# A change to a kernel

A Trainium2 kernel in Tile for eight cores. Each change is traced through the code before it is run; then its result is given, and at the end why.

## The inputs

From the reference program:

~~~python
kernel_name = 'mk_early_fusion_d1_tok_img768_r4_15b259'
~~~

The reference program's inputs, by name, type and shape, before any split over the cores:

~~~text
x: bfloat16 [32, 224, 224, 3]
txt: bfloat16 [32, 77, 192]
L0_tok_W: bfloat16 [192, 768]
L0_tok_b: bfloat16 [192]
L0_tok_cls_token: bfloat16 [1, 1, 192]
L0_tok_pos_embed: bfloat16 [1, 197, 192]
L0_attn_Wq: bfloat16 [192, 192]
L0_attn_bq: bfloat16 [192]
L0_attn_Wk: bfloat16 [192, 192]
L0_attn_bk: bfloat16 [192]
L0_attn_Wv: bfloat16 [192, 192]
L0_attn_bv: bfloat16 [192]
L0_attn_Wo: bfloat16 [192, 192]
L0_attn_bo: bfloat16 [192]
L0_ffn_Wsc: bfloat16 [192, 4]
L0_ffn_bsc: bfloat16 [4]
L0_ffn_W1c: bfloat16 [4, 192, 768]
L0_ffn_b1c: bfloat16 [4, 768]
L0_ffn_W2c: bfloat16 [4, 768, 192]
L0_ffn_b2c: bfloat16 [4, 192]
L0_ffn_Wsu: bfloat16 [192, 4]
L0_ffn_bsu: bfloat16 [4]
L0_ffn_W1u: bfloat16 [4, 192, 768]
L0_ffn_b1u: bfloat16 [4, 768]
L0_ffn_W2u: bfloat16 [4, 768, 192]
L0_ffn_b2u: bfloat16 [4, 192]
~~~

## The kernel

This version passes the check below. Parts that the changes do not touch are left out, as marked.

~~~python
import numpy as np
import ml_dtypes
import concourse.bass as bass
from concourse import mybir
F32 = mybir.dt.float32
BF = mybir.dt.bfloat16
U16 = mybir.dt.uint16
I32 = mybir.dt.int32
ALU = mybir.AluOpType
ACTF = mybir.ActivationFunctionType
AX = mybir.AxisListType
NB = 4
S = 274
NT = NB * S
TT = 9
TW = TT * 128
D = 192
F = 768
CAP = 2192
NS = 1536
def input_shard_spec():
    return {
        "x": (("core_a", "core_b", "hbm"), None, None, None),
        "txt": (("core_a", "core_b", "hbm"), None, None),
    }
def _tables():
    bf = ml_dtypes.bfloat16
    r = np.arange(128)
    h4, half, j = r // 32, (r % 32) // 16, r % 16
    cs = np.zeros((128, 3, S), np.float32)
    s = np.arange(S, dtype=np.float32)
    for g in range(3):
        d = 64 * g + 16 * h4 + j
        inv = (1.0 / (np.float32(10000.0) ** ((d // 2).astype(np.float32) * 2.0 / D))).astype(np.float32)
# ... lines 35 to 40 stand in the diff
        ind[1, S * b] = 1.0
        ind[0, S * b + 1 : S * b + 197] = 1.0
    valid = np.zeros((128, TT), np.float32)
    valid[:] = ((np.arange(TT)[None, :] * 128 + r[:, None]) < NT).astype(np.float32)
    tb = np.zeros((128, 264), np.float32)
    tb[:, 0:128] = r[:, None] < r[None, :]
    tb[:, 128:256] = r[:, None] % 16 == r[None, :] % 16
    tb[:, 256:264] = r[:, None] // 16 == np.arange(8)[None, :]
    tf = np.zeros((128, 192), np.float32)
    tf[:, 0:96] = 16 * np.arange(96)
    tf[:, 96:112] = np.arange(16) - 7.5
    tf[:, 112:121] = 128 * np.arange(9) - 2
    tf[:, 121:133] = np.arange(12)
    tf[:, 133] = r
    tf[:, 134] = r - 64
    tf[:, 136:154] = np.repeat(128 * (np.arange(9) - 9), 2)
    tf[:, 154:163] = (1 - valid) * 1536 - 7.5
# ... lines 58 to 65 stand in the diff
    )
def kernel(tc, ins, outs):
# ... lines 68 to 76 stand in the diff
    tf_d = nc.inline_tensor(tf_np, name="tf_tab")
    with tc.sbuf_pool(name="const", bufs=1) as cp, tc.sbuf_pool(name="work", bufs=3) as wp, tc.psum_pool(
# ... lines 79 to 187 stand in the diff
                    )
                pv = ps[:].rearrange("p w (b h e) -> p e b h w", b=NB, e=2)
                for e in range(2):
                    dst = (
                        XT[:, 2 * th + e, 0:NT]
# ... lines 193 to 227 stand in the diff
                    z[:], lhsT=XT[:, s, 128 * t : 128 * t + 128], rhs=ws[:, s, :], start=(s == 0), stop=False
# ... lines 229 to 390 stand in the diff
        nc.vector.tensor_tensor(
            out=df[:], in0=lg[:, :, 0, :], in1=mx[:, :, 0:1].broadcast_to([128, TT, 4]), op=ALU.subtract
        )
        nc.scalar.activation(out=df[:], in_=df[:], func=ACTF.Exp)
        mxb = mx[:].unsqueeze(3).broadcast_to([128, TT, 2, 4])
        eq = cp.tile([128, TT, 2, 4], F32, name="eq")
        nc.vector.tensor_tensor(out=eq[:], in0=lg[:], in1=mxb, op=ALU.is_equal)
        oh = cp.tile([128, TT, 2, 4], BF, name="oh")
        cm = cp.tile([128, TT, 2], F32, name="cm")
        nc.vector.tensor_copy(out=oh[:, :, :, 0], in_=eq[:, :, :, 0])
        nc.vector.tensor_tensor(out=oh[:, :, :, 1], in0=eq[:, :, :, 1], in1=eq[:, :, :, 0], op=ALU.is_gt)
        nc.vector.tensor_tensor(out=cm[:], in0=eq[:, :, :, 1], in1=eq[:, :, :, 0], op=ALU.max)
        nc.vector.tensor_tensor(out=oh[:, :, :, 2], in0=eq[:, :, :, 2], in1=cm[:], op=ALU.is_gt)
        nc.vector.tensor_tensor(out=cm[:], in0=cm[:], in1=eq[:, :, :, 2], op=ALU.max)
# ... lines 405 to 407 left out
        nc.vector.tensor_tensor(out=oh8, in0=oh8, in1=valid.unsqueeze(2).broadcast_to([128, TT, 8]), op=ALU.mult)
        pc = cp.tile([128, TT], F32, name="pc")
        nc.vector.tensor_reduce(out=pc[:], in_=df[:], axis=AX.X, op=ALU.add)
# ... lines 411 to 413 left out
        nc.vector.tensor_tensor(
            out=v4[:], in0=ohc, in1=pc[:].unsqueeze(1).broadcast_to([128, 4, TT]), op=ALU.mult
# ... lines 416 to 418 left out
        hs = [cp.tile([128, NS, 2], BF, name=f"hs{l}", tag=("tB", "tC")[l], bufs=1) for l in range(2)]
# ... lines 420 to 422 left out
        with tc.collective(replica_groups=[list(range(8))], shared_outs=[every[:]], sems=1) as cc:
            (recv,) = cc.sems
            cc.remote_dma_broadcast_einops(
                every[:], v4[:].rearrange("p e t -> p (e t)"), remote_sem=recv, repeat="R p f -> S p R f"
            )
            tot = cp.tile([128, 8], BF, name="tot")
            with nc.allow_low_precision(reason="counts up to 9 are exact in bf16"):
                nc.vector.tensor_reduce(out=tot[:], in_=oh72.rearrange("p (t x) -> p x t", x=8), axis=AX.X, op=ALU.add)
            pr = m1([128, 80])
            nc.tensor.matmul(pr[:, 0:72], lhsT=tri, rhs=oh72, start=True, stop=False, skip_group_check=True)
            for j in range(1, TT):
                nc.tensor.matmul(
                    pr[:, 8 * j : 72], lhsT=on128[:], rhs=oh72[:, 0 : 72 - 8 * j], start=False, stop=(j == TT - 1),
                    skip_group_check=True,
                )
            nc.tensor.matmul(pr[:, 72:80], lhsT=on128[:], rhs=tot[:], start=True, stop=True, skip_group_check=True)
            kc = cp.tile([128, 8, 9], BF, name="kc")
            nc.vector.tensor_tensor(
                out=kc[:], in0=pr[:, 72:80].unsqueeze(2).broadcast_to([128, 8, 9]),
                in1=k9.unsqueeze(1).broadcast_to([128, 8, 9]), op=ALU.is_gt,
            )
            nb = cp.tile([128, 2, 4], F32, name="nb")
            nc.vector.tensor_reduce(out=nb[:].rearrange("p l e -> p (l e)"), in_=kc[:], axis=AX.X, op=ALU.add)
            nc.vector.tensor_copy(out=st[:, :, 1:4], in_=nb[:, :, 0:3])
            nc.vector.tensor_tensor(out=st[:, :, 2:4], in0=st[:, :, 2:4], in1=nb[:, :, 0:2], op=ALU.add)
            nc.vector.tensor_tensor(out=st[:, :, 3:4], in0=st[:, :, 3:4], in1=nb[:, :, 0:1], op=ALU.add)
            t1 = cp.tile([128, TT, 8], F32, name="t1")
            nc.vector.scalar_tensor_tensor(
                out=t1[:], in0=st[:].rearrange("p l e -> p (l e)").unsqueeze(1).broadcast_to([128, TT, 8]),
                scalar=128.0, in1=pr[:, 0:72].rearrange("p (t x) -> p t x", x=8), op0=ALU.mult, op1=ALU.add,
            )
            nc.vector.tensor_tensor(out=t1[:], in0=t1[:], in1=oh8, op=ALU.mult)
            sl = cp.tile([128, TT, 2], F32, name="sl")
            nc.vector.tensor_reduce(
                out=sl[:], in_=t1[:].rearrange("p t (l e) -> p t l e", l=2), axis=AX.X, op=ALU.add
            )
            nc.vector.tensor_tensor(
                out=sl[:], in0=sl[:], in1=inval.unsqueeze(2).broadcast_to([128, TT, 2]), op=ALU.add
# ... lines 461 to 463 left out
            nc.vector.tensor_scalar(out=hi[:], in0=sl[:], scalar1=RND, scalar2=RND, op0=ALU.add, op1=ALU.subtract)
            lo = cp.tile([128, TT, 2], F32, name="lo")
            nc.vector.tensor_tensor(out=lo[:], in0=sl[:], in1=hi[:], op=ALU.subtract)
            lo18 = lo[:].rearrange("p t l -> p (t l)")
            A = cp.tile([128, 18, 16], BF, name="A")
            nc.vector.tensor_tensor(
                out=A[:], in0=lo18.unsqueeze(2).broadcast_to([128, 18, 16]),
                in1=lo16.unsqueeze(1).broadcast_to([128, 18, 16]), op=ALU.is_equal,
# ... lines 472 to 474 left out
            nc.vector.tensor_tensor(
                out=AA[:, :, 1, :], in0=A[:], in1=tcon.unsqueeze(2).broadcast_to([128, 18, 16]), op=ALU.mult
# ... lines 477 to 480 left out
            for l in range(2):
                nc.vector.tensor_tensor(
                    out=B[l][:], in0=hi[:, :, l : l + 1].broadcast_to([128, TT, 96]),
                    in1=hi96.unsqueeze(1).broadcast_to([128, TT, 96]), op=ALU.is_equal,
                )
                ps = m1([128, 96])
                for t in range(TT):
                    nc.tensor.matmul(
                        ps[0:32, :], lhsT=AA[:, 2 * t + l].rearrange("p a b -> p (a b)"), rhs=B[l][:, t, :],
# ... lines 490 to 493 left out
                ps = m1([128, 96])
# ... lines 495 to 503 left out
                if l == 0:
                    nc.vector.tensor_tensor(
                        out=cj[:], in0=i12.unsqueeze(1).unsqueeze(3).broadcast_to([128, 2, 12, 3]),
                        in1=st[:, :, 1:4].unsqueeze(2).broadcast_to([128, 2, 12, 3]), op=ALU.is_ge,
                    )
                    nc.vector.tensor_reduce(out=ejf[:], in_=cj[:], axis=AX.X, op=ALU.add)
                    nc.vector.tensor_copy(out=eji[:, 0:12], in_=ejf[:, 0, :])
                    nc.vector.tensor_scalar_add(eji[:, 12:24], ejf[:, 1, :], 4.0)
            for l in range(2):
                nc.gpsimd.tensor_scalar(
                    out=YT[l][64:128, 0:NS, 1].rearrange("p (j s) -> p j s", s=128),
                    in0=ejf[64:128, l, :].unsqueeze(2).broadcast_to([64, 12, 128]),
# ... lines 516 to 518 left out
            m8b = m8.unsqueeze(1).broadcast_to([128, 18, 8])
            nc.vector.tensor_tensor(
                out=RL[:, 0], in0=lo18.unsqueeze(2).broadcast_to([128, 18, 8]), in1=m8b, op=ALU.mult
            )
            nc.vector.tensor_tensor(
                out=RL[:, 1], in0=hi[:].rearrange("p t l -> p (t l)").unsqueeze(2).broadcast_to([128, 18, 8]),
                in1=m8b, op=ALU.mult,
            )
            ps = m1([128, 144])
            for k in range(2):
                nc.tensor.matmul(
                    ps[:], lhsT=msel, rhs=RL[:, k].rearrange("p a b -> p (a b)"), start=(k == 0), stop=(k == 1)
                )
            nc.vector.tensor_scalar(
                out=idt[:].rearrange("p t l s -> p (t l s)"), in0=ps[:], scalar1=2.0, scalar2=15.0,
                op0=ALU.mult, op1=ALU.add,
# ... lines 535 to 543 left out
        def bisect(it):
            w = 2.0 ** (-it - 1)
            cmp_ = wp.tile([128, 4, 72], BF, name="cmp_")
            nc.vector.tensor_tensor(
                out=cmp_[:], in0=ev[:], in1=cand[:].unsqueeze(2).broadcast_to([128, 4, 72]), op=ALU.is_ge
            )
            cnt = wp.tile([128, 4], BF, name="cnt")
            with nc.allow_low_precision(reason="counts up to 72 are exact in bf16"):
                nc.vector.tensor_reduce(out=cnt[:], in_=cmp_[:], axis=AX.X, op=ALU.add)
            ps = m1([128, 4])
            nc.tensor.matmul(ps[:], lhsT=on128[:], rhs=cnt[:], start=True, stop=True)
            stp = wp.tile([128, 4], F32, name="stp")
            nc.vector.tensor_scalar(
                out=stp[:], in0=ps[:], scalar1=float(CAP), scalar2=w, op0=ALU.is_ge, op1=ALU.mult
            )
            nc.vector.scalar_tensor_tensor(
                out=cand[:], in0=stp[:], scalar=(-w / 2 if it + 1 < NIT else -w), in1=cand[:], op0=ALU.add, op1=ALU.add
# ... lines 561 to 565 left out
        G = [cp.tile([128, TW, 2], BF, name=f"G{l}", tag=("tG", "tH")[l], bufs=1) for l in range(2)]
        tmp = cp.tile([128, TT, D], F32, name="tmp", tag="tF", bufs=1)
        ga_ = {}
        def stage1(j):
            l, jj = divmod(j, 12)
            p1 = s2([128, 2, 512])
# ... lines 572 to 575 left out
            for m in range(6):
                o = pf[:, 128 * m : 128 * m + 128]
                nc.tensor.matmul(
                    o, lhsT=w1a[:, bass.ds(v, 1), 128 * m : 128 * m + 128].rearrange("p a b -> p (a b)"), rhs=x0,
                    start=True, stop=False, skip_group_check=True,
                )
                nc.tensor.matmul(
                    o, lhsT=w1b[:, bass.ds(v, 1), 128 * m : 128 * m + 128].rearrange("p a b -> p (a b)"), rhs=x1,
                    start=False, stop=True, skip_group_check=True,
                )
            ga = wp.tile([128, 6, 128], BF, name="ga")
            nc.scalar.activation(out=ga[:].rearrange("p a b -> p (a b)"), in_=pf[:, 0:768], func=ACTF.Gelu)
            ga_[j] = ga
        yb_ = {}
        def stage2(j):
            ga = ga_.pop(j)
            Y = m1([128, D])
            for m in range(6):
                nc.tensor.matmul(
                    Y[:], lhsT=ga[:, m, :], rhs=w2[:, bass.ds(ev_regs[j], 1), m, :].rearrange("p a b -> p (a b)"),
                    start=(m == 0), stop=(m == 5),
                )
            yb = wp.tile([128, D], BF, name="yb")
            nc.scalar.copy(out=yb[:], in_=Y[:])
            yb_[j] = yb
        def stage3(j):
# ... lines 602 to 609 stand in the diff
                for q in range(3):
                    nc.gpsimd.indirect_copy(
                        G[l][:, 384 * q : 384 * q + 384, :], YT[l][:],
                        idq[l][:, 24 * q : 24 * q + 24], i_know_this_is_slow=True,
                    )
        idq = []
        for l in range(2):
            q_ = cp.tile([128, 72], U16, name=f"idq{l}")
            nc.vector.tensor_copy(out=q_[:].rearrange("p (t s) -> p t s", s=8), in_=idt[:, :, l, :])
            idq.append(q_)
        def back(l, t):
            z = m1([128, D])
            nc.tensor.matmul(
                z[:], lhsT=G[l][0:68, 128 * t : 128 * t + 128, 1], rhs=b2[0:68, l, :], start=True, stop=False,
# ... lines 624 to 630 stand in the diff
        for j in range(26):
            if j < 24:
                stage1(j)
            if 1 <= j < 25:
                stage2(j - 1)
            if j >= 2:
                stage3(j - 2)
            if j < NIT:
                bisect(j)
            if 16 <= j < 25:
                z = back(0, j - 16)
                nc.vector.tensor_tensor(out=tmp[:, j - 16, :], in0=z[:], in1=h[:, j - 16, :], op=ALU.add)
        dl = cp.tile([128, 4, TT], F32, name="dl")
        nc.vector.tensor_tensor(
            out=dl[:], in0=v4[:], in1=cand[:].unsqueeze(2).broadcast_to([128, 4, TT]), op=ALU.is_lt
        )
        nc.vector.tensor_tensor(out=dl[:], in0=dl[:], in1=ohc, op=ALU.mult)
        dr = cp.tile([128, TT], F32, name="dr")
        nc.vector.tensor_reduce(out=dr[:], in_=dl[:].rearrange("p e t -> p t e"), axis=AX.X, op=ALU.add)
        mine = cp.tile([128, TT, D], BF, name="mine")
        gath = cp.tile([128, 8, TT, D], BF, name="gath", tag="tA", bufs=1)
        for t in range(TT):
            z = back(1, t)
            nc.vector.scalar_tensor_tensor(
                out=mine[:, t, :], in0=z[:], scalar=dr[:, t : t + 1], in1=tmp[:, t, :], op0=ALU.mult, op1=ALU.add
            )
        ov = out[:, :, :].rearrange("b s d -> (b s) d").rearrange("(r n) d -> n r d", r=8)
        with tc.collective(replica_groups=[list(range(8))], shared_outs=[gath[:]], sems=3) as cc:
            for q in range(3):
                cc.remote_dma_broadcast_einops(
                    gath[:, :, 3 * q : 3 * q + 3, :], mine[:, 3 * q : 3 * q + 3, :], remote_sem=cc.sems[q],
                    repeat="R p t f -> S p R t f",
                )
            for q in range(3):
                cc.wait_inc(cc.sems[q], 16, acquire=[gath[:, :, 3 * q : 3 * q + 3, :]])
                for t in range(3 * q, 3 * q + 3):
                    n = min(128, NT - 128 * t)
                    eng = nc.sync if t % 2 else nc.scalar
                    eng.dma_start(out=ov[128 * t : 128 * t + n, :, :], in_=gath[0:n, :, t, :])
~~~

## The check

Each version is built for the chip and then run in the instruction-level simulator with its race detector on. The run must end, and the outputs must be finite and agree with the reference within bounds. A version can fail by a data race, a semaphore race, a deadlock, NaN or inf, wrong values, a read of memory that it has not written, or a refusal by the build. The simulator fills memory that was never written with NaN and refuses most reads of bytes that still belong to an earlier tile. Tile gives a tile its slot at its first write; tiles of one tag take their slots in the order in which the code first writes them, while other ready work may be reordered; a deadlock over slots is found when the kernel is built.

## Change 1, to the kernel above

~~~diff
--- before.py
+++ after.py
@@ -35,6 +35,7 @@
         ang = s[None, :] * inv[:, None]
         sgn = np.where(d % 2 == 0, -1.0, 1.0)[:, None]
         cs[:, g, :] = np.where(half[:, None] == 0, np.cos(ang), sgn * np.sin(ang))
+    ident = np.eye(128, dtype=np.float32)
     dup = ((r[:, None] // 32 == r[None, :] // 32) & (r[:, None] % 16 == r[None, :] % 16)).astype(np.float32)
     ind = np.zeros((2, TW), np.float32)
     for b in range(NB):
@@ -58,8 +59,7 @@
     tf[:, 163:172] = valid
     return (
         cs.astype(bf),
-        dup.astype(bf),
-        np.eye(128, dtype=np.float32).astype(bf),
+        np.concatenate([ident, dup], 1).astype(bf),
         ind.astype(bf),
         tb.astype(bf),
         tf,
@@ -68,9 +68,8 @@
     nc = tc.nc
     out = outs[0]
     I = {k: v[tuple(slice(None) for _ in v.shape)] for k, v in ins.items()}
-    cs_np, dup_np, id_np, ind_np, tb_np, tf_np = _tables()
+    cs_np, id_np, ind_np, tb_np, tf_np = _tables()
     cs_d = nc.inline_tensor(cs_np, name="cs_tab")
-    dup_d = nc.inline_tensor(dup_np, name="dup_tab")
     id_d = nc.inline_tensor(id_np, name="id_tab")
     ind_d = nc.inline_tensor(ind_np, name="ind_tab")
     tb_d = nc.inline_tensor(tb_np, name="tb_tab")
@@ -79,109 +78,112 @@
         name="ps", bufs=1
     ) as pp:
         def m1(shape, dt=F32):
-            return pp.tile(shape, dt, tag="m1", bufs=4, name="m1")
-        def s2(shape):
-            return pp.tile(shape, F32, tag="s2", bufs=2, name="s2")
+            return pp.tile(shape, dt, tag="m1", bufs=2, name="m1")
+        def s2(shape, dt=F32):
+            return pp.tile(shape, dt, tag="s2", bufs=2, name="s2")
+        def ol(nm):
+            return pp.tile([128, S], F32, tag=nm, bufs=1, name=nm)
         xr = cp.tile([112, 8, 672], BF, name="xr", tag="tB", bufs=1)
         xv = I["x"].rearrange("b (h e i) w c -> (b h e) i (w c)", e=2, i=8)
-        for q in range(2):
-            nc.sync.dma_start(out=xr[:, :, 336 * q : 336 * q + 336], in_=xv[:, :, 336 * q : 336 * q + 336])
-        ident = cp.tile([128, 128], BF, name="ident")
-        nc.scalar.dma_start(out=ident[:], in_=id_d[:, :])
-        wt0 = cp.tile([128, F], BF, name="wt0")
-        wt1 = cp.tile([64, F], BF, name="wt1")
-        nc.scalar.dma_start(out=wt0[:], in_=I["L0_tok_W"][0:128, :])
-        nc.scalar.dma_start(out=wt1[:], in_=I["L0_tok_W"][128:192, :])
+        idd = cp.tile([128, 256], BF, name="idd")
+        ident, dup = idd[:, 0:128], idd[:, 128:256]
+        wt = cp.tile([128, 2, F], BF, name="wt")
+        wqk = cp.tile([128, 2, 2, D], BF, name="wqk")
+        wv = cp.tile([128, 2, D], BF, name="wv")
+        cs = cp.tile([128, 3, S], BF, name="cs")
         hb = nc.dram_tensor("hb_scratch", [NT, D], BF)
         hbv = hb[:, :].rearrange("(b s) d -> b s d", b=NB)
+        add = cp.tile([128, TT, D], BF, name="add", tag="tG", bufs=1)
+        ind = cp.tile([128, TW], BF, name="ind", tag="tH", bufs=1)
+        bc = cp.tile([128, D], BF, name="bc")
+        wos = cp.tile([128, 3, D], BF, name="wos")
+        nc.sync.dma_start(out=xr[:, 0:4, :], in_=xv[:, 0:4, :])
+        nc.sync.dma_start(out=xr[:, 4:8, :], in_=xv[:, 4:8, :])
+        nc.scalar.dma_start(out=idd[:], in_=id_d[:, :])
+        nc.scalar.dma_start(out=wt[:, 0, :], in_=I["L0_tok_W"][0:128, :])
+        nc.scalar.dma_start(out=wt[0:64, 1, :], in_=I["L0_tok_W"][128:192, :])
         nc.gpsimd.dma_start(out=hbv[:, 0:197, :], in_=I["L0_tok_pos_embed"][0:1, :, :].broadcast_to([NB, 197, D]))
         nc.gpsimd.dma_start(out=hbv[:, 197:S, :], in_=I["txt"])
-        ind = cp.tile([128, TW], BF, name="ind", tag="tH", bufs=1)
-        nc.gpsimd.memset(ind[:], 0.0)
+        for qk, nm in enumerate("qk"):
+            w = I["L0_attn_W" + nm]
+            nc.scalar.dma_start(out=wqk[:, 0, qk, :], in_=w[0:128, :])
+            nc.sync.dma_start(out=wqk[0:64, 1, qk, :], in_=w[128:192, :])
+            nc.sync.dma_start(
+                out=wqk[64:65, 1, qk, :], in_=I["L0_attn_b" + nm].rearrange("(o d) -> o d", o=1)
+            )
+        dm = cp.tile([128, 8], F32, name="dm")
+        nc.vector.memset(dm[:], 0.0)
+        nc.scalar.activation(out=dm[:], in_=dm[:], func=ACTF.Exp)
+        nc.vector.memset(ind[:], 0.0)
+        nc.vector.memset(bc[:], 0.0)
+        nc.vector.memset(add[:, 8, :], 0.0)
         nc.sync.dma_start(out=ind[0:2, :], in_=ind_d[:, :])
-        bc = cp.tile([128, D], BF, name="bc")
-        nc.gpsimd.memset(bc[:], 0.0)
         nc.sync.dma_start(out=bc[0:1, :], in_=I["L0_tok_b"].rearrange("(o d) -> o d", o=1))
         nc.sync.dma_start(out=bc[1:2, :], in_=I["L0_tok_cls_token"][0, :, :])
-        add = cp.tile([128, TT, D], BF, name="add", tag="tG", bufs=1)
-        nc.gpsimd.memset(add[:, 8, :], 0.0)
         nc.sync.dma_start(out=add[:, 0:8, :], in_=hb[0:1024, :].rearrange("(t p) d -> p t d", p=128))
         nc.sync.dma_start(out=add[0:72, 8, :], in_=hb[1024:1096, :])
-        cs = cp.tile([128, 3, S], BF, name="cs")
-        nc.scalar.dma_start(out=cs[:], in_=cs_d[:, :, :])
-        dup = cp.tile([128, 128], BF, name="dup")
-        nc.scalar.dma_start(out=dup[:], in_=dup_d[:, :])
-        def load_w(nm, bname):
-            a = cp.tile([128, D], BF, name=nm + "_a")
-            b = cp.tile([65, D], BF, name=nm + "_b")
-            w = I["L0_attn_" + nm]
-            nc.scalar.dma_start(out=a[:], in_=w[0:128, :])
-            nc.scalar.dma_start(out=b[0:64, :], in_=w[128:192, :])
-            nc.scalar.dma_start(out=b[64:65, :], in_=I["L0_attn_" + bname].rearrange("(o d) -> o d", o=1))
-            return a, b
-        def strips(nm, src):
-            res = []
-            for k, t in enumerate(src):
-                P = t.shape[0]
-                o = cp.tile([P, 3, 4, 2, 16], BF, name=f"{nm}_s{k}")
-                for g in range(3):
-                    sv = t[:, 64 * g : 64 * g + 64].rearrange("p (h j) -> p h j", h=4)
-                    nc.gpsimd.tensor_copy(out=o[:, g, :, 0, :], in_=sv)
-                    sp = t[:, 64 * g : 64 * g + 64].rearrange("p (h i two) -> p h i two", h=4, two=2)
-                    op = o[:, g, :, 1, :].rearrange("p h (i two) -> p h i two", two=2)
-                    nc.gpsimd.tensor_copy(out=op[:, :, :, 0], in_=sp[:, :, :, 1])
-                    nc.gpsimd.tensor_copy(out=op[:, :, :, 1], in_=sp[:, :, :, 0])
-                res.append(o)
-            return res
-        wqs = strips("wq", load_w("Wq", "bq"))
-        wks = strips("wk", load_w("Wk", "bk"))
-        wv = load_w("Wv", "bv")
-        wos = cp.tile([128, 3, D], BF, name="wos")
-        nc.gpsimd.memset(wos[:], 0.0)
+        nc.scalar.dma_start(out=wv[:, 0, :], in_=I["L0_attn_Wv"][0:128, :])
+        nc.sync.dma_start(out=wv[0:64, 1, :], in_=I["L0_attn_Wv"][128:192, :])
+        nc.sync.dma_start(out=wv[64:65, 1, :], in_=I["L0_attn_bv"].rearrange("(o d) -> o d", o=1))
+        nc.sync.dma_start(out=cs[:], in_=cs_d[:, :, :])
+        XT = cp.tile([128, 6, TW], BF, name="XT", tag="tA", bufs=1)
+        nc.gpsimd.memset(XT[:, :, NT:TW], 0.0)
+        XTb = XT[:, :, 0:NT].rearrange("p s (b f) -> p s b f", b=NB)
+        nc.gpsimd.memset(XTb[:, :, :, 197:S], 0.0)
+        nc.gpsimd.memset(XTb[:, :, :, 0:1], 0.0)
+        mhalf = cp.tile([128, 1], F32, name="mhalf")
+        nc.gpsimd.memset(mhalf[:], -0.5)
+        rk = cp.tile([128, 3, NB, 384], BF, name="rk", tag="tE", bufs=1)
+        nc.gpsimd.memset(rk[:, :, :, S:384], 0.0)
+        vt = cp.tile([128, NB, 3, 208], BF, name="vt", tag="tD", bufs=1)
+        nc.vector.memset(vt[:, :, 2, :], 0.0)
+        nc.vector.memset(vt[:, :, :, 192:208], 1.0)
+        on32 = cp.tile([128, 32], BF, name="on32")
+        nc.vector.memset(on32[:], 1.0)
+        aT = cp.tile([128, 3, TW], BF, name="aT")
+        nc.vector.memset(aT[:, :, NT:TW], 0.0)
+        nc.vector.memset(wos[:], 0.0)
         for h4 in range(4):
-            nc.scalar.dma_start(
+            nc.sync.dma_start(
                 out=wos[32 * h4 : 32 * h4 + 16, :, :],
                 in_=I["L0_attn_Wo"].rearrange("(g h j) d -> h j g d", g=3, h=4)[h4],
             )
-        nc.scalar.dma_start(out=wos[16:17, 0, :], in_=I["L0_attn_bo"].rearrange("(o d) -> o d", o=1))
-        XT = cp.tile([128, 6, TW], BF, name="XT", tag="tA", bufs=1)
-        nc.gpsimd.memset(XT[:, :, NT:TW], 0.0)
-        for s in range(6):
-            XTb = XT[:, s, 0:NT].rearrange("p (b f) -> p b f", b=NB)
-            nc.gpsimd.memset(XTb[:, :, 0:1], 0.0)
-            nc.gpsimd.memset(XTb[:, :, 197:S], 0.0)
-        wtp = []
-        for nm, t in (("0", wt0), ("1", wt1)):
-            P = t.shape[0]
-            o = cp.tile([P, 16, 48], BF, name="wtp" + nm)
+        nc.sync.dma_start(out=wos[112:113, 2, :], in_=I["L0_attn_bo"].rearrange("(o d) -> o d", o=1))
+        NR = 3
+        nrs = []
+        for i in range(NR):
+            n_ = cp.tile([128, 256], BF, name=f"nr{i}")
+            nc.vector.memset(n_[:, 192:256], 0.0)
+            nc.vector.memset(n_[:, 192:193], 1.0)
+            nrs.append(n_)
+        wtp = cp.tile([128, 2, 16, 48], BF, name="wtp")
+        wtq = cp.tile([128, 2, 3, 16, 16], BF, name="wtq")
+        for k, P in ((0, 128), (1, 64)):
             for c in range(3):
-                nc.gpsimd.tensor_copy(
-                    out=o[:].rearrange("p i (j c) -> p i j c", c=3)[:, :, :, c],
-                    in_=t[:, 256 * c : 256 * c + 256].rearrange("p (i j) -> p i j", i=16),
-                )
-            o2 = cp.tile([P, 3, 16, 16], BF, name="wtq" + nm)
-            nc.gpsimd.tensor_copy(out=o2[:], in_=o[:].rearrange("p i (t u) -> p t i u", t=3))
-            wtp.append(o2)
+                nc.vector.tensor_copy(
+                    out=wtp[0:P, k].rearrange("p i (j c) -> p i j c", c=3)[:, :, :, c],
+                    in_=wt[0:P, k, 256 * c : 256 * c + 256].rearrange("p (i j) -> p i j", i=16),
+                )
+            nc.scalar.copy(out=wtq[0:P, k], in_=wtp[0:P, k].rearrange("p i (t u) -> p t i u", t=3))
         ws = cp.tile([128, 6, D], BF, name="ws")
         for th in range(3):
             ps = m1([128, 2, D], BF)
             for e in range(2):
-                nc.tensor.transpose(
-                    ps[:, e, 0:128], wtp[0][:, th, 8 * e : 8 * e + 8, :].rearrange("p i u -> p (i u)"), ident[:]
-                )
-                nc.tensor.transpose(
-                    ps[:, e, 128:192], wtp[1][:, th, 8 * e : 8 * e + 8, :].rearrange("p i u -> p (i u)"), ident[0:64, 0:64]
-                )
-            nc.vector.tensor_copy(out=ws[:, 2 * th : 2 * th + 2, :], in_=ps[:])
+                for k, P in ((0, 128), (1, 64)):
+                    nc.tensor.transpose(
+                        ps[:, e, 128 * k : 128 * k + P],
+                        wtq[0:P, k, th, 8 * e : 8 * e + 8, :].rearrange("p i u -> p (i u)"),
+                        ident[0:P, 0:P],
+                    )
+            nc.scalar.copy(out=ws[:, 2 * th : 2 * th + 2, :], in_=ps[:])
         xq = cp.tile([112, 14, 3, 8, 16], BF, name="xq", tag="tC", bufs=1)
-        k = 0
-        for hf in range(2):
-            for th in range(3):
-                (nc.vector if th < 2 else nc.gpsimd).tensor_copy(
-                    out=xq[:, 7 * hf : 7 * hf + 7, th],
-                    in_=xr[:].rearrange("p i (w t u) -> p t w i u", t=3, u=16)[:, th, 7 * hf : 7 * hf + 7],
-                )
-                ps = m1([128, 7, 112], BF)
+        xrv = xr[:].rearrange("p i (w t u) -> p t w i u", t=3, u=16)
+        for th in range(3):
+            nc.vector.tensor_copy(out=xq[:, 0:7, th], in_=xrv[:, th, 0:7])
+            nc.gpsimd.tensor_copy(out=xq[:, 7:14, th], in_=xrv[:, th, 7:14])
+        for th in range(3):
+            for hf in range(2):
+                ps = s2([128, 7, 112], BF)
                 for w in range(7):
                     nc.tensor.transpose(
                         ps[:, w, :], xq[:, 7 * hf + w, th].rearrange("p i u -> p (i u)"), ident[0:112, 0:112]
@@ -193,35 +195,45 @@
                         .rearrange("p (b f) -> p b f", b=NB)[:, :, 1:197]
                         .rearrange("p b (h w) -> p b h w", w=14)[:, :, :, 7 * hf : 7 * hf + 7]
                     )
-                    if k % 2:
+                    if e:
                         nc.scalar.copy(out=dst, in_=pv[:, e])
                     else:
                         nc.vector.tensor_copy(out=dst, in_=pv[:, e])
-                    k += 1
+        sqk = cp.tile([128, 2, 2, 12, 2, 16], BF, name="sqk")
+        for kk, P in ((0, 128), (1, 65)):
+            sv = wqk[0:P, kk].rearrange("p q (h j) -> p q h j", j=16)
+            nc.vector.tensor_copy(out=sqk[0:P, kk, :, :, 0, :], in_=sv)
+            for qk in range(2):
+                sp_ = wqk[0:P, kk, qk].rearrange("p (h i two) -> p h i two", h=12, two=2)
+                op_ = sqk[0:P, kk, qk, :, 1, :].rearrange("p h (i two) -> p h i two", two=2)
+                nc.vector.tensor_copy(out=op_[:, :, :, 0], in_=sp_[:, :, :, 1])
+                nc.vector.tensor_copy(out=op_[:, :, :, 1], in_=sp_[:, :, :, 0])
         h = cp.tile([128, TT, D], F32, name="h")
-        mhalf = cp.tile([128, 1], F32, name="mhalf")
-        nc.gpsimd.memset(mhalf[:], -0.5)
-        def layernorm(t, dst0, dst1):
-            st = wp.tile([128, 6], F32, name="st")
-            nc.vector.bn_stats(out=st[:], in_=h[:, t, :])
-            mv = wp.tile([128, 2], F32, name="mv")
-            nc.vector.bn_aggr(out=mv[:], in_=st[:])
-            rs = wp.tile([128, 1], F32, name="rs")
+        hnT = cp.tile([128, 2, TW], BF, name="hnT")
+        qf = cp.tile([128, 3, NT], BF, name="qf", tag="tF", bufs=1)
+        lnc = [0]
+        def stats(t):
+            st_ = wp.tile([128, 6], F32, name="st")
+            nc.vector.bn_stats(out=st_[:], in_=h[:, t, :])
+            mv = wp.tile([128, 2], F32, name="mv", bufs=4)
+            nc.vector.bn_aggr(out=mv[:], in_=st_[:])
+            rs = wp.tile([128, 1], F32, name="rs", bufs=4)
             nc.gpsimd.tensor_scalar_add(rs[:], mv[:, 1:2], 1e-5)
             nc.gpsimd.tensor_tensor(out=rs[:], in0=rs[:], in1=mhalf[:], op=ALU.pow)
-            nr = wp.tile([128, D], BF, name="nr")
+            return mv, rs
+        def norm(t, mvrs, dst):
+            mv, rs = mvrs
+            nr = nrs[lnc[0] % NR]
+            lnc[0] += 1
             nc.vector.tensor_scalar(
-                out=nr[:], in0=h[:, t, :], scalar1=mv[:, 0:1], scalar2=rs[:], op0=ALU.subtract, op1=ALU.mult
+                out=nr[:, 0:D], in0=h[:, t, :], scalar1=mv[:, 0:1], scalar2=rs[:], op0=ALU.subtract, op1=ALU.mult
             )
             ps = m1([128, 2, 128], BF)
-            nc.tensor.transpose(ps[:, 0, :], nr[:, 0:128], ident[:])
-            nc.tensor.transpose(ps[0:64, 1, :], nr[:, 128:192], ident[:])
-            nc.scalar.copy(out=dst0[:, 128 * t : 128 * t + 128], in_=ps[:, 0, :])
-            nc.vector.tensor_copy(out=dst1[0:64, 128 * t : 128 * t + 128], in_=ps[0:64, 1, :])
-        hnT0 = cp.tile([128, TW], BF, name="hnT0")
-        hnT1 = cp.tile([65, TW], BF, name="hnT1")
-        nc.gpsimd.memset(hnT1[64:65, :], 1.0)
-        for t in range(TT):
+            nc.tensor.transpose(ps[:, 0, :], nr[:, 0:128], ident)
+            nc.tensor.transpose(ps[:, 1, :], nr[:, 128:256], ident)
+            nc.scalar.copy(out=dst, in_=ps[:])
+        held = {}
+        def frontA(t):
             z = m1([128, D])
             for s in range(6):
                 nc.tensor.matmul(
@@ -229,162 +241,209 @@
                 )
             nc.tensor.matmul(z[:], lhsT=ind[:, 128 * t : 128 * t + 128], rhs=bc[:], start=False, stop=True)
             nc.vector.tensor_tensor(out=h[:, t, :], in0=z[:], in1=add[:, t, :], op=ALU.add)
-            layernorm(t, hnT0, hnT1)
-        qf = cp.tile([128, 3, NT], BF, name="qf", tag="tF", bufs=1)
-        rk = cp.tile([128, 3, NB, 384], BF, name="rk", tag="tE", bufs=1)
-        nc.gpsimd.memset(rk[:, :, :, S:384], 0.0)
-        vt = cp.tile([128, NB, 3, 12, 32], BF, name="vt", tag="tD", bufs=1)
-        nc.gpsimd.memset(vt[:], 0.0)
-        nc.gpsimd.memset(vt[:, :, :, :, 16:17], 1.0)
-        on32 = cp.tile([128, 32], BF, name="on32")
-        nc.gpsimd.memset(on32[:], 1.0)
-        aT = cp.tile([128, 3, TW], BF, name="aT")
-        nc.gpsimd.memset(aT[:, :, NT:TW], 0.0)
-        for b in range(NB):
+            held[t] = stats(t)
+        def frontB(t):
+            norm(t, held.pop(t), hnT[:, :, 128 * t : 128 * t + 128])
+        def proj(b, g, qk):
+            ps = m1([128, S])
+            for kk, P in ((0, 128), (1, 65)):
+                nc.tensor.matmul(
+                    ps[:],
+                    lhsT=sqk[0:P, kk, qk, 4 * g : 4 * g + 4].rearrange("p h f j -> p (h f j)"),
+                    rhs=hnT[0:P, kk, S * b : S * b + S],
+                    start=(kk == 0),
+                    stop=(kk == 1),
+                )
+            return ps
+        def qproj(b, g):
+            ps = proj(b, g, 0)
+            nc.vector.tensor_tensor(out=qf[:, g, S * b : S * b + S], in0=ps[:], in1=cs[:, g, :], op=ALU.mult)
+        def kproj(b, g):
+            ps = proj(b, g, 1)
+            kf = wp.tile([128, S], BF, name="kf")
+            nc.vector.tensor_tensor(out=kf[:], in0=ps[:], in1=cs[:, g, :], op=ALU.mult)
+            held["k", b, g] = kf
+        def kdup(b, g):
+            ps2 = m1([128, S])
+            nc.tensor.matmul(ps2[:], lhsT=dup, rhs=held.pop(("k", b, g))[:], start=True, stop=True)
+            nc.scalar.copy(out=rk[:, g, b, 0:S], in_=ps2[:])
+        def vproj(b, kt):
+            m = min(128, S - 128 * kt)
+            ps = m1([128, D])
+            for kk, P in ((0, 128), (1, 65)):
+                nc.tensor.matmul(
+                    ps[0:m, :],
+                    lhsT=hnT[0:P, kk, S * b + 128 * kt : S * b + 128 * kt + m],
+                    rhs=wv[0:P, kk, :],
+                    start=(kk == 0),
+                    stop=(kk == 1),
+                )
+            nc.vector.tensor_copy(out=vt[0:m, b, kt, 0:192], in_=ps[0:m, :])
+        OFF = (0, 274, 420)
+        pts = {}
+        OL = {}
+        def score(b, g, hp):
             c0 = S * b
-            for g in range(3):
-                for wsx, isq in ((wqs, True), (wks, False)):
-                    ps = m1([128, S])
-                    for kk, hn in enumerate((hnT0, hnT1)):
+            sp = s2([128, 2, 512])
+            for kt in range(3):
+                for hh in range(2):
+                    r0 = 32 * (2 * hp + hh)
+                    n = S - 128 * kt
+                    nc.tensor.matmul(
+                        sp[:, hh, OFF[kt] : OFF[kt] + n],
+                        lhsT=rk[r0 : r0 + 32, g, b, 128 * kt : 128 * kt + 128],
+                        rhs=qf[r0 : r0 + 32, g, c0 + 128 * kt : c0 + S],
+                        start=True,
+                        stop=True,
+                        skip_group_check=True,
+                    )
+            pt = wp.tile([128, 2, 548], BF, name="pt", bufs=4)
+            nc.scalar.activation(out=pt[:, :, 0:438], in_=sp[:, :, 0:438], func=ACTF.Exp, scale=0.25)
+            pm = pt[:].rearrange("p h (k c) -> p h k c", c=274)[:, :, :, 0:128]
+            nc.gpsimd.affine_select(
+                out=pm, in_=pm, pattern=[[0, 2], [0, 2], [1, 128]], compare_op=ALU.is_ge, fill=0.0, base=0,
+                channel_multiplier=-1,
+            )
+            pm2 = pt[:, :, 420:438]
+            nc.gpsimd.affine_select(
+                out=pm2, in_=pm2, pattern=[[0, 2], [1, 18]], compare_op=ALU.is_ge, fill=0.0, base=0,
+                channel_multiplier=-1,
+            )
+            pts[b, g, hp] = pt
+        def av(b, g, hp):
+            if hp == 0:
+                OL[b, g] = (ol("O"), ol("L"))
+            O, L = OL[b, g]
+            pt = pts.pop((b, g, hp))
+            for dst in (O, L):
+                for kt in range(3):
+                    for hh in range(2):
+                        h4 = 2 * hp + hh
+                        n = S - 128 * kt
+                        c = 16 * (4 * g + h4)
                         nc.tensor.matmul(
-                            ps[:],
-                            lhsT=wsx[kk][:, g].rearrange("p h f j -> p (h f j)"),
-                            rhs=hn[:, c0 : c0 + S],
-                            start=(kk == 0),
-                            stop=(kk == 1),
+                            dst[32 * h4 : 32 * h4 + 32, 128 * kt : S],
+                            lhsT=vt[:, b, kt, c : c + 32] if dst is O else on32[:],
+                            rhs=pt[:, hh, OFF[kt] : OFF[kt] + n],
+                            start=(kt == 0),
+                            stop=(kt == 2),
+                            skip_group_check=True,
                         )
-                    if isq:
-                        nc.vector.tensor_tensor(out=qf[:, g, c0 : c0 + S], in0=ps[:], in1=cs[:, g, :], op=ALU.mult)
-                    else:
-                        kf = wp.tile([128, S], BF, name="kf")
-                        nc.vector.tensor_tensor(out=kf[:], in0=ps[:], in1=cs[:, g, :], op=ALU.mult)
-                        ps2 = m1([128, S])
-                        nc.tensor.matmul(ps2[:], lhsT=dup[:], rhs=kf[:], start=True, stop=True)
-                        nc.scalar.copy(out=rk[:, g, b, 0:S], in_=ps2[:])
-            for kt in range(3):
-                m = min(128, S - 128 * kt)
-                ps = m1([128, D])
-                for kk, hn in enumerate((hnT0, hnT1)):
-                    nc.tensor.matmul(
-                        ps[0:m, :],
-                        lhsT=hn[:, c0 + 128 * kt : c0 + 128 * kt + m],
-                        rhs=wv[kk][:],
-                        start=(kk == 0),
-                        stop=(kk == 1),
-                    )
-                nc.vector.tensor_copy(
-                    out=vt[0:m, b, kt, :, 0:16], in_=ps[0:m, :].rearrange("p (h j) -> p h j", h=12)
-                )
-            for g in range(3):
-                O = m1([128, S])
-                L = m1([128, S])
-                for hp in range(2):
-                    sp = s2([128, 2, 512])
-                    for kt in range(3):
-                        for hh in range(2):
-                            r0 = 32 * (2 * hp + hh)
-                            o0 = (0, 274, 420)[kt]
-                            n = S - 128 * kt
-                            nc.tensor.matmul(
-                                sp[:, hh, o0 : o0 + n],
-                                lhsT=rk[r0 : r0 + 32, g, b, 128 * kt : 128 * kt + 128],
-                                rhs=qf[r0 : r0 + 32, g, c0 + 128 * kt : c0 + S],
-                                start=True,
-                                stop=True,
-                                skip_group_check=True,
-                            )
-                    pt = wp.tile([128, 2, 548], BF, name="pt")
-                    nc.scalar.activation(out=pt[:, :, 0:438], in_=sp[:, :, 0:438], func=ACTF.Exp, scale=0.25)
-                    pm = pt[:].rearrange("p h (k c) -> p h k c", c=274)[:, :, :, 0:128]
-                    nc.gpsimd.affine_select(
-                        out=pm, in_=pm, pattern=[[0, 2], [0, 2], [1, 128]], compare_op=ALU.is_ge, fill=0.0, base=0,
-                        channel_multiplier=-1,
-                    ) if False else None
-                    for hh in range(2):
-                        pm = pt[:, hh].rearrange("p (k c) -> p k c", c=274)[:, :, 0:128]
-                        nc.gpsimd.affine_select(
-                            out=pm, in_=pm, pattern=[[0, 2], [1, 128]], compare_op=ALU.is_ge, fill=0.0, base=0,
-                            channel_multiplier=-1,
-                        )
-                    pm2 = pt[:, :, 420:438]
-                    nc.gpsimd.affine_select(
-                        out=pm2, in_=pm2, pattern=[[0, 2], [1, 18]], compare_op=ALU.is_ge, fill=0.0, base=0,
-                        channel_multiplier=-1,
-                    )
-                    for dst, lw in ((O, None), (L, on32)):
-                        for kt in range(3):
-                            for hh in range(2):
-                                h4 = 2 * hp + hh
-                                o0 = (0, 274, 420)[kt]
-                                n = S - 128 * kt
-                                w_ = vt[:, b, kt, 4 * g + h4, :] if lw is None else lw[:]
-                                nc.tensor.matmul(
-                                    dst[32 * h4 : 32 * h4 + 32, 128 * kt : S],
-                                    lhsT=w_,
-                                    rhs=pt[:, hh, o0 : o0 + n],
-                                    start=(kt == 0),
-                                    stop=(kt == 2),
-                                    skip_group_check=True,
-                                )
+            if hp == 1:
+                del OL[b, g]
                 rl = wp.tile([128, S], F32, name="rl")
                 nc.vector.reciprocal(out=rl[:], in_=L[:])
-                nc.vector.tensor_tensor(out=aT[:, g, c0 : c0 + S], in0=O[:], in1=rl[:], op=ALU.mult)
+                nc.vector.tensor_tensor(out=aT[:, g, S * b : S * b + S], in0=O[:], in1=rl[:], op=ALU.mult)
         w1a = cp.tile([128, 8, F], BF, name="w1a")
         w1b = cp.tile([65, 8, F], BF, name="w1b")
         w2 = cp.tile([128, 8, 6, D], BF, name="w2")
         b2 = cp.tile([128, 2, D], BF, name="b2")
-        nc.vector.memset(b2[0:64], 0.0)
-        nc.vector.tensor_copy(out=b2[0:64, :, 128:192], in_=ident[0:64, 0:64].unsqueeze(1).broadcast_to([64, 2, 64]))
         wr0 = cp.tile([128, 8], BF, name="wr0")
         wr1 = cp.tile([65, 8], BF, name="wr1")
-        for ci, c in enumerate(("c", "u")):
-            e0 = 4 * ci
-            W1 = I["L0_ffn_W1" + c]
-            nc.sync.dma_start(out=w1a[:, e0 : e0 + 4, :], in_=W1[:, 0:128, :].rearrange("e k f -> k e f"))
-            nc.sync.dma_start(out=w1b[0:64, e0 : e0 + 4, :], in_=W1[:, 128:192, :].rearrange("e k f -> k e f"))
-            nc.sync.dma_start(
-                out=w1b[64:65, e0 : e0 + 4, :], in_=I["L0_ffn_b1" + c].rearrange("(o e) f -> o e f", o=1)
-            )
-            for e in range(4):
-                nc.sync.dma_start(
-                    out=w2[:, e0 + e, :, :], in_=I["L0_ffn_W2" + c][e].rearrange("(m p) d -> p m d", p=128)
-                )
-            nc.sync.dma_start(out=b2[64:68, ci, :], in_=I["L0_ffn_b2" + c])
-            nm = "L0_ffn_Ws" + c
-            nc.sync.dma_start(out=wr0[:, e0 : e0 + 4], in_=I[nm][0:128, :])
-            nc.sync.dma_start(out=wr1[0:64, e0 : e0 + 4], in_=I[nm][128:192, :])
-            nc.sync.dma_start(out=wr1[64:65, e0 : e0 + 4], in_=I["L0_ffn_bs" + c].rearrange("(o e) -> o e", o=1))
         tf = cp.tile([128, 192], F32, name="tf")
-        nc.sync.dma_start(out=tf[:], in_=tf_d[:, :])
         tb = cp.tile([128, 264], BF, name="tb")
-        nc.sync.dma_start(out=tb[:], in_=tb_d[:, :])
+        on128 = cp.tile([128, 128], BF, name="on128")
+        gT = cp.tile([128, TW + 8, 2], BF, name="gT")
+        st = cp.tile([128, 2, 4], F32, name="stt")
+        lg = cp.tile([128, TT, 2, 4], F32, name="lg")
         tri, msel, m8 = tb[:, 0:128], tb[:, 128:256], tb[:, 256:264]
         hi96, lo16, k9, i12 = tf[:, 0:96], tf[:, 96:112], tf[:, 112:121], tf[:, 121:133]
         pcol, pm64, tcon, inval, valid = tf[:, 133:134], tf[:, 134:135], tf[:, 136:154], tf[:, 154:163], tf[:, 163:172]
-        on128 = cp.tile([128, 128], BF, name="on128")
-        nc.vector.memset(on128[:], 1.0)
-        gT = cp.tile([128, TW + 8, 2], BF, name="gT")
-        nc.vector.memset(gT[64:128, :, 1], 1.0)
-        nc.vector.memset(gT[:, TW : TW + 2, 0], 0.0)
-        nc.vector.memset(gT[0:64, TW : TW + 2, 1], 0.0)
-        YT = [cp.tile([128, NS + 16, 2], BF, name=f"YT{l}", tag=("tD", "tE")[l], bufs=1) for l in range(2)]
-        for l in range(2):
-            nc.vector.memset(YT[l][:, NS : NS + 16, :], 0.0)
-        st = cp.tile([128, 2, 4], F32, name="stt")
-        nc.vector.memset(st[:], 0.0)
-        lg = cp.tile([128, TT, 2, 4], F32, name="lg")
-        for t in range(TT):
+        def load_ffn():
+            nc.sync.dma_start(out=tf[:], in_=tf_d[:, :])
+            nc.sync.dma_start(out=tb[:], in_=tb_d[:, :])
+            for ci, c in enumerate("cu"):
+                e0 = 4 * ci
+                nm = "L0_ffn_Ws" + c
+                nc.sync.dma_start(out=wr0[:, e0 : e0 + 4], in_=I[nm][0:128, :])
+                nc.sync.dma_start(out=wr1[0:64, e0 : e0 + 4], in_=I[nm][128:192, :])
+                nc.sync.dma_start(out=wr1[64:65, e0 : e0 + 4], in_=I["L0_ffn_bs" + c].rearrange("(o e) -> o e", o=1))
+                W1 = I["L0_ffn_W1" + c]
+                nc.sync.dma_start(out=w1a[:, e0 : e0 + 4, :], in_=W1[:, 0:128, :].rearrange("e k f -> k e f"))
+                nc.sync.dma_start(out=w1b[0:64, e0 : e0 + 4, :], in_=W1[:, 128:192, :].rearrange("e k f -> k e f"))
+                nc.sync.dma_start(
+                    out=w1b[64:65, e0 : e0 + 4, :], in_=I["L0_ffn_b1" + c].rearrange("(o e) f -> o e f", o=1)
+                )
+                for e in range(4):
+                    nc.sync.dma_start(
+                        out=w2[:, e0 + e, :, :], in_=I["L0_ffn_W2" + c][e].rearrange("(m p) d -> p m d", p=128)
+                    )
+                nc.sync.dma_start(out=b2[64:68, ci, :], in_=I["L0_ffn_b2" + c])
+        def ffn_consts():
+            nc.gpsimd.memset(b2[0:64], 0.0)
+            nc.gpsimd.tensor_copy(
+                out=b2[0:64, :, 128:192], in_=ident[0:64, 0:64].unsqueeze(1).broadcast_to([64, 2, 64])
+            )
+            nc.gpsimd.memset(on128[:], 1.0)
+            nc.gpsimd.memset(gT[64:128, TW : TW + 2, 1], 1.0)
+            nc.gpsimd.memset(gT[:, TW : TW + 2, 0], 0.0)
+            nc.gpsimd.memset(gT[0:64, TW : TW + 2, 1], 0.0)
+            nc.gpsimd.memset(st[:], 0.0)
+        def woA(t):
             z = m1([128, D])
             for g in range(3):
                 nc.tensor.matmul(
                     z[:], lhsT=aT[:, g, 128 * t : 128 * t + 128], rhs=wos[:, g, :], start=(g == 0), stop=(g == 2)
                 )
             nc.vector.tensor_tensor(out=h[:, t, :], in0=z[:], in1=h[:, t, :], op=ALU.add)
-            layernorm(t, gT[:, 0:TW, 0], gT[:, 0:TW, 1])
+            held["w", t] = stats(t)
+        def woB(t):
+            norm(t, held.pop(("w", t)), gT[:, 128 * t : 128 * t + 128, :].rearrange("p n k -> p k n"))
+        def woC(t):
             ps = m1([128, 8])
             nc.tensor.matmul(ps[:], lhsT=gT[:, 128 * t : 128 * t + 128, 0], rhs=wr0[:], start=True, stop=False)
             nc.tensor.matmul(ps[:], lhsT=gT[0:65, 128 * t : 128 * t + 128, 1], rhs=wr1[:], start=False, stop=True)
             nc.vector.tensor_copy(out=lg[:, t].rearrange("p c e -> p (c e)"), in_=ps[:])
+        P = lambda f, *a: (lambda: f(*a))
+        def qkv(b):
+            return (
+                [P(kproj, b, 0), P(qproj, b, 0), P(kdup, b, 0), P(kproj, b, 1), P(qproj, b, 1), P(kdup, b, 1)]
+                + [P(kproj, b, 2), P(qproj, b, 2), P(kdup, b, 2)]
+                + [P(vproj, b, kt) for kt in range(3)]
+            )
+        frontA(0)
+        frontA(1)
+        frontB(0)
+        frontA(2)
+        frontB(1)
+        frontB(2)
+        for f in qkv(0):
+            f()
+        load_ffn()
+        ffn_consts()
+        fills = [
+            [P(frontA, 3), P(frontA, 4), P(frontB, 3), P(frontB, 4)] + qkv(1),
+            [P(frontA, 5), P(frontA, 6), P(frontB, 5), P(frontB, 6)] + qkv(2)
+            + [P(woA, 0), P(woA, 1), P(woB, 0), P(woB, 1), P(woC, 0), P(woC, 1)],
+            [P(frontA, 7), P(frontA, 8), P(frontB, 7), P(frontB, 8)] + qkv(3)
+            + [P(woA, 2), P(woA, 3), P(woB, 2), P(woB, 3), P(woC, 2), P(woC, 3)],
+            [P(woA, 4), P(woA, 5), P(woB, 4), P(woB, 5), P(woC, 4), P(woC, 5)],
+        ]
+        units = [(b, g, hp) for b in range(NB) for g in range(3) for hp in range(2)]
+        LAG = 2
+        for k in range(len(units) + LAG):
+            if k < len(units):
+                score(*units[k])
+                fl = fills[units[k][0]]
+                i = k % 6
+                n = len(fl)
+                lo_, hi_ = n * i // 6, n * (i + 1) // 6
+                for f in fl[lo_:hi_]:
+                    f()
+            if k >= LAG:
+                av(*units[k - LAG])
+        woA(6)
+        woA(7)
+        woB(6)
+        woA(8)
+        woB(7)
+        woC(6)
+        woB(8)
+        woC(7)
+        woC(8)
+        YT = [cp.tile([128, NS + 16, 2], BF, name=f"YT{l}", tag=("tD", "tE")[l], bufs=1) for l in range(2)]
+        for l in range(2):
+            nc.gpsimd.memset(YT[l][:, NS : NS + 16, :], 0.0)
         mx = cp.tile([128, TT, 2], F32, name="mx")
         nc.vector.tensor_reduce(out=mx[:], in_=lg[:], axis=AX.X, op=ALU.max)
         df = cp.tile([128, TT, 4], F32, name="df")
@@ -602,8 +661,8 @@
             l, jj = divmod(j, 12)
             yb = yb_.pop(j)
             pt_ = m1([128, 2, 128], BF)
-            nc.tensor.transpose(pt_[:, 0, :], yb[:, 0:128], ident[:])
-            nc.tensor.transpose(pt_[0:64, 1, :], yb[:, 128:192], ident[:])
+            nc.tensor.transpose(pt_[:, 0, :], yb[:, 0:128], ident)
+            nc.tensor.transpose(pt_[0:64, 1, :], yb[:, 128:192], ident)
             nc.vector.tensor_copy(out=YT[l][:, 128 * jj : 128 * jj + 128, 0], in_=pt_[:, 0, :])
             nc.vector.tensor_copy(out=YT[l][0:64, 128 * jj : 128 * jj + 128, 1], in_=pt_[0:64, 1, :])
             if jj == 11:
@@ -624,7 +683,7 @@
                 skip_group_check=True,
             )
             nc.tensor.matmul(
-                z[:, 0:128], lhsT=G[l][:, 128 * t : 128 * t + 128, 0], rhs=ident[:], start=False, stop=True,
+                z[:, 0:128], lhsT=G[l][:, 128 * t : 128 * t + 128, 0], rhs=ident, start=False, stop=True,
                 skip_group_check=True,
             )
             return z
~~~

### Trace

1. The diff in order.
 - Tables: `dup` joins `ident` in one `idd` tile [128,256].
 - PSUM: `m1` goes from 4 buffers to 2, `s2` takes a dtype, and `ol` adds the tags "O" and "L".
 - Loads are merged into `wt`, `wqk` and `wv` and spread over queues. Many memsets move.
 - `nrs` holds three fixed norm tiles with a ones column. `hnT` is [128,2,TW] and `sqk` replaces the strips.
 - `vt` shrinks to [128,4,3,208], and the bias row of `wos` moves to row 112, g=2.
 - Attention becomes `score`, `fills` and `av` with `LAG = 2`. The output projection becomes `woA`, `woB` and `woC`, placed inside the fills for tiles 0 to 5.
 - `ident[:]` becomes `ident` in later stages.

2. PSUM space. An `s2([128, 2, 512])` tile in F32 is 4096 bytes, so 2 banks; two buffers take 4. `m1` takes 2, "O" 1 (274*4 = 1096 bytes) and "L" 1. The sum is 8 of the 8 banks that the Trainium skill's PSUM page gives. The BF `s2([128, 7, 112])` is 1568 bytes and fits its slot.

3. Do two `m1` buffers deadlock? `frontA` drains z in its `tensor_tensor`, `kproj` drains into `kf`, `kdup` into `rk`, and `norm` into `dst`. No function keeps an `m1` tile past its own drain. In routing, `pr` is live until `t1`, with at most one further `ps` printed beside it. The printed lines close this.

4. Is row 64 of `hnT` the ones row? `n_[:, 192:256]` is zeroed, then `n_[:, 192:193]` is set to 1.0; `norm` writes only `nr[:, 0:D]`, columns 0 to 191. Transposing `nr[:, 128:256]` puts column 192 on partition 64 of half 1. `proj` reads `hnT[0:65, 1, ...]`, and the same row serves `gT[0:65, ..., 1]` in `woC`. The row is correct.

5. Is the narrower `vt` right? Head index x reads columns 16x to 16x+31; for x=11 that is 176 to 207, within 208. Columns 192 to 207 hold 1.0, so O rows 112 to 127 for g=2 carry the softmax sum, and dividing by L gives 1. `wos[112:113, 2, :]` holds the bias there. Other upper rows carry a neighbouring head, met by zero rows of `wos`. For kt=2, `vt` is zero in columns 0 to 191 past the 18 rows, and `pm2` masks `pt`. This agrees.

6. `sqk` layout: 16*(4g+h4)+j equals the former 64g+16*h4+j, and `sqk[0:P, kk, qk, 4g:4g+4]` flattens to 128 columns. Row 64 of `wqk` half 1 is loaded by the bias DMA before use.

7. `affine_select` on `pm` now covers [128,2,2,128] with three pattern entries 2, 2, 128. Columns 0–127 and 274–401 of each head are written by the Exp over 0:438. Sizes match, and the operand is in SBUF, so GpSimd may touch it. `pt` columns past 438 are not read.

8. Does each projection follow its front tiles? Batch 0 covers tokens 0–273, tiles 0–2, all normed before `qkv(0)`. Batch 1 covers 274–547, tiles 2–4; `fills[0]` puts `frontB` 3 and 4 ahead of `qkv(1)`. Batch 2 ends at 821 in tile 6, batch 3 at 1095 in tile 8; both are preceded. The fills for b end at its sixth unit, before the next batch's first `score`.

9. Does each `woA` follow the `av` that writes its columns? `aT[:, g, S*b : S*b+S]` is written only in `av(b, g, 1)`, issued at k = unit + 2. `fills[1]` has 4+12+6 = 22 entries; `woA(0)` is index 16, inside slice 14..18 for i=4, so k=10. The last unit of batch 0, number 5, is averaged at k=7. Closed for tiles 0 and 1.

10. `fills[2]`, also 22 entries: `woA(2)` runs at k=16. It reads tokens 256–383, batches 0 and 1; unit 11 is done at k=13. `woA(3)` reads 384–511, batch 1. Both are covered.

11. `fills[3]` has only 6 entries, one per unit: slice 6*0//6 = 0 to 6*1//6 = 1. So `woA(4)` runs at k=18, after `score(*units[18])` and before that trip's `av`. It reads `aT[:, g, 512:640]`, that is batch 1 through 547 and batch 2 from 548. Batch 2 owns units 12–17. The write for (2,0,1), unit 13, came at k=15 and for (2,1,1), unit 15, at k=17. The write for (2,2,1), unit 17, comes at k=19. What do columns 548–639 of g=2 hold at `woA(4)`?

12. The only other write of `aT` is `memset(aT[:, :, NT:TW], 0.0)`, columns 1096 to 1151. So these 92 columns have no writer traced before the read. Tile builds its dependencies from access history; the later write is ordered after this read rather than before it. Reordering cannot repair it, since the later write is ordered after this read.

13. At k=19 the fill is `woA(5)`, reading 640–767, still ahead of `av(*units[17])` in the same trip. It meets the same gap in all 128 columns of g=2. From `woB(4)` at k=20 the damage reaches `gT`.

14. What is in those bytes? `aT` is its own tag in `cp` with one buffer, so no earlier tile of that tag owned them. The simulator's fill is NaN. The matmul with `aT[:, 2, 512:640]` as lhsT puts NaN into the output partitions for tokens 548–639, then into `h[:, 4, :]`, the statistics, `gT` and the logits. The zero rows of `wos` do not help, since NaN times zero stays NaN.

15. SBUF: `vt` loses 4224 bytes, but its tag `tD` only 3008, since `YT0` there takes 6208; `pt` gains one buffer of 2192 and `nrs` adds 384, so there is no growth.

16. Weighing: the early `woA(4)` and `woA(5)` are certain on every schedule and sit ahead of routing and the output. The read is ordered, so it is no race. The forecast is failure by the NaN fill flowing from never-written `aT` columns. A direct report of an unwritten read is the near alternative.

Verdict before the run: it produces NaN or inf (chance of passing: 4 in 100).

### Result

The version read memory that it had not written, or went out of bounds.

~~~text
concourse.bass_interp.WorkerFailure: Worker process crashed during simulation: 1 (exit code 1), 2 (exit code 1), 3 (exit code 1), 4 (exit code 1), 5 (exit code 1), 6 (exit code 1), 7 (exit code 1), 8 (exit code 1)
Worker 1 raised RuntimeError: Attempt to read data for sbuf tensor aT_154 (id: 22) accessed memory that's partially uninitialized
(The other workers' errors are in this exception's `raised`, and on stderr.)
~~~

## Trying a fix

Steps 11 to 13 found it: the uninitialized `aT` in the message is the g=2 batch-2 range read by `woA(4)` at k=18 and `woA(5)` at k=19, before `av(2, 2, 1)`. Both must start at k=20 or later; the other fills already comply.

~~~diff
--- before.py
+++ after.py
@@ -418,5 +418,6 @@
             [P(frontA, 7), P(frontA, 8), P(frontB, 7), P(frontB, 8)] + qkv(3)
             + [P(woA, 2), P(woA, 3), P(woB, 2), P(woB, 3), P(woC, 2), P(woC, 3)],
-            [P(woA, 4), P(woA, 5), P(woB, 4), P(woB, 5), P(woC, 4), P(woC, 5)],
+            [lambda: None] * 3
+            + [P(woA, 4), P(woA, 5), P(woB, 4), P(woB, 5), P(woC, 4), P(woC, 5)],
         ]
         units = [(b, g, hp) for b in range(NB) for g in range(3) for hp in range(2)]
~~~

With nine entries the slices begin at 0, 1, 3, 4, 6 and 7. The three empty calls fill k=18 and k=19, so `woA(4)` comes at k=20 and `woA(5)` at k=21, after the last batch-2 write. The A, B, C order stays, all six calls end at k=23, and no tile is added. At most two statistics pairs wait. The main risk is a later fault in routing or the values that the stop hid; the printed lines show none. Chance of passing: 87 in 100.

The patched version passed the check.

The pass bears out the order fault of steps 11 to 13, though it was not run on a chip. Three empty calls move both reads after `av(2, 2, 1)`, so each read now waits for that write, and the patch cures the fault. It gives up projection fill in trips k=18 and k=19. The padding is counted by hand for `LAG = 2`: at `LAG = 3` unit 17 would be averaged at k=20, after that trip's fill, and the count would need mending.

## Why change 1 failed

The deciding rule comes from the code and the check: a read is ordered only after writes that the program has already issued, and the simulator refuses a plain matmul's read of bytes that nothing has written. The memset of `aT[:, :, NT:TW]` does not cover these columns. In the earlier passing kernel the projection loop stood after the whole attention loop.

A chip would be harmed too: by the code, the matmul takes whatever bytes lie there into `h`, and the real `aT` values are written only afterwards. Not run.

The trace in hindsight. The trace reached the real cause, though it named NaN as the first sign, and the run stopped at the read itself. Step 11 decided it. Recounting holds for the trips and column counts of steps 9 to 13.

False is step 14, "puts NaN into the output partitions": the read of `aT` was refused, so no such matmul result was reported. The close of step 13, "the damage reaches `gT`", falls with it; that step's counts stand. False too is step 16's ranking, "NaN fill flowing from never-written `aT` columns"; its near alternative, "A direct report of an unwritten read", is what happened. The result and repair settle the doubts over PSUM slots, `vt`, `wos` row 112 and `affine_select`: the patched version keeps them unchanged and passes.

To carry over. When work is spread over a lagged software pipeline by index arithmetic, compute the trip of each reader and of the last writer of every column it reads, and where the trips are equal, which of the two comes first inside the trip. Shorter fill lists deserve their own count, because with fewer entries ahead of them the same calls land in earlier trips.
